# A change to a kernel

A Trainium2 kernel in Tile for eight cores. Each change is traced through the code before it is run; then its result is given, and at the end why.

## The inputs

From the reference program:

~~~python
kernel_name = 'mk_cond_seq_d2_seqx_r2_0f648b'
~~~

The reference program's inputs, by name, type and shape, before any split over the cores:

~~~text
x: bfloat16 [8, 512, 512]
fside_BxS_0: bfloat16 [8, 512]
cond_1024: bfloat16 [8, 512]
L0_cond_Wq: bfloat16 [512, 512]
L0_cond_bq: bfloat16 [512]
L0_cond_Wk: bfloat16 [512, 512]
L0_cond_bk: bfloat16 [512]
L0_cond_Wv: bfloat16 [512, 512]
L0_cond_bv: bfloat16 [512]
L0_cond_W1: bfloat16 [512, 2048]
L0_cond_b1: bfloat16 [2048]
L0_cond_W2: bfloat16 [2048, 512]
L0_cond_b2: bfloat16 [512]
L0_cond_Wc: bfloat16 [1024, 3072]
L0_cond_bc: bfloat16 [3072]
L0_cond_ln1_g: bfloat16 [512]
L0_cond_ln1_b: bfloat16 [512]
L0_cond_ln2_g: bfloat16 [512]
L0_cond_ln2_b: bfloat16 [512]
L1_cond_norm1_g: bfloat16 [512]
L1_cond_norm1_b: bfloat16 [512]
L1_cond_Wq: bfloat16 [512, 512]
L1_cond_Wk: bfloat16 [512, 512]
L1_cond_Wv: bfloat16 [512, 512]
L1_cond_Wo: bfloat16 [512, 512]
L1_cond_norm2_g: bfloat16 [512]
L1_cond_norm2_b: bfloat16 [512]
L1_cond_W1: bfloat16 [512, 2048]
L1_cond_W2: bfloat16 [2048, 512]
L1_cond_ada_W: bfloat16 [512, 3072]
L1_cond_ada_b: bfloat16 [3072]
~~~

## The kernel

This version passes the check below.

~~~python
import numpy as np
import ml_dtypes
from concourse import bass, mybir
AF = mybir.ActivationFunctionType
ALU = mybir.AluOpType
AX = mybir.AxisListType
BF = mybir.dt.bfloat16
F32 = mybir.dt.float32
I32 = mybir.dt.int32
ALL = ("core_a", "core_b", "hbm")
GROUPS = [list(range(8))]
EPS = 1e-5
def input_shard_spec():
    return {
        "x": (ALL, None, None),
        "L0_cond_Wc": (None, ALL),
        "L0_cond_bc": (ALL,),
        "L1_cond_ada_W": (None, ALL),
        "L1_cond_ada_b": (ALL,),
    }
def _constants():
    ident = np.eye(128, dtype=np.float32)
    rot = np.zeros((128, 128), np.float32)
    for h in range(4):
        for j in range(16):
            rot[32 * h + 2 * j + 1, 32 * h + j] = -1.0
            rot[32 * h + 2 * j, 32 * h + 16 + j] = 1.0
    inv = 1.0 / 10000.0 ** (np.arange(0, 32, 2, dtype=np.float32) / 32)
    fr = np.outer(np.arange(512, dtype=np.float32), inv)
    emb = np.concatenate([fr, fr], -1)
    cos = np.tile(np.cos(emb).T, (4, 1))
    sin = np.tile(np.sin(emb).T, (4, 1))
    sel = np.zeros((2, 128, 128), np.float32)
    one = np.zeros((2, 128, 32), np.float32)
    blk = np.zeros((128, 32), np.float32)
    for e in range(2):
        one[e, :, 16 * e:16 * e + 16] = 1.0
        for h in range(4):
            sel[e, 32 * h + 16 * e, 32 * h:32 * h + 32] = 1.0
    for h in range(4):
        blk[32 * h:32 * h + 32, 8 * h:8 * h + 8] = 1.0
    return np.concatenate([ident, rot, cos, sin, sel[0], sel[1], one[0], one[1], blk], 1).astype(ml_dtypes.bfloat16)
def kernel(tc, ins, outs):
    nc = tc.nc
    out = outs[0]
    V, S, G, T = nc.vector, nc.scalar, nc.gpsimd, nc.tensor
    from contextlib import ExitStack
    with ExitStack() as es:
        wp = es.enter_context(tc.sbuf_pool(name="wp", bufs=1))
        ap_ = es.enter_context(tc.sbuf_pool(name="ap", bufs=1))
        rp = es.enter_context(tc.sbuf_pool(name="rp", bufs=2))
        pp = es.enter_context(tc.psum_pool(name="pp", bufs=1))
        ps2 = es.enter_context(tc.psum_pool(name="ps2", bufs=2))
        mmn = [0]
        def mm_tile(dt=F32, shape=(128, 512), n=4):
            mmn[0] += 1
            return pp.tile(list(shape), dt, name=f"mm{mmn[0] % n}")
        cst = wp.tile([128, 1632], BF, name="cst")
        tcr = wp.tile([16, 512], BF, name="tcr")
        wc = wp.tile([128, 8, 384], BF, name="wc")
        ada = wp.tile([128, 4, 384], BF, name="ada")
        xin = wp.tile([128, 4, 512], BF, name="xin")
        b2row = wp.tile([1, 512], BF, name="b2row")
        cdr = nc.inline_tensor(_constants(), name="kconst")
        def wtile(name, kt, n, tag=None):
            return wp.tile([128, kt, n], BF, name=tag or "w_" + name)
        def wload(t, name, eng, step=None):
            kt = t.shape[1]
            src = ins[name][:, :].rearrange("(k p) n -> p k n", p=128)
            step = step or kt
            for a in range(0, kt, step):
                eng.dma_start(t[:, a:a + step, :], src[:, a:a + step, :])
            return t
        wz = ap_.tile([128, 640], BF, name="wz")
        V.memset(wz[:], 0.0)
        wzp = mm_tile()
        for i in range(14):
            T.matmul(wzp[:], wz[:, 0:128], wz[:, 128:640], start=True, stop=True)
        nc.sync.dma_start(tcr[0:8, :], ins["fside_BxS_0"][:, :])
        nc.scalar.dma_start(tcr[8:16, :], ins["cond_1024"][:, :])
        nc.sync.dma_start(cst[:, 0:128], cdr[:, 0:128])
        voff = {}
        def vload(names, nm, eng):
            rows = sum(ins[n].shape[0] // 128 for n in names)
            t = wp.tile([rows, 128], BF, name="vr" + nm)
            r = 0
            for n in names:
                k = ins[n].shape[0] // 128
                voff[n] = (nm, r)
                eng.dma_start(t[r:r + k, :], ins[n][:].rearrange("(k p) -> k p", p=128))
                r += k
            return t
        vra = vload(["L0_cond_bc", "L0_cond_ln1_g", "L0_cond_ln1_b", "L0_cond_bq", "L0_cond_bv"], "a", nc.gpsimd)
        xv = ins["x"][0, :, :].rearrange("(t p) d -> p t d", p=128)
        wcv = ins["L0_cond_Wc"][:, :].rearrange("(k p) n -> p k n", p=128)
        nc.scalar.dma_start(xin[:, 0:2, :], xv[:, 0:2, :])
        wq0 = wload(wtile("L0_cond_Wq", 4, 512), "L0_cond_Wq", nc.sync, 2)
        nc.scalar.dma_start(wc[:, 0:2, :], wcv[:, 0:2, :])
        nc.scalar.dma_start(wc[:, 2:4, :], wcv[:, 2:4, :])
        nc.sync.dma_start(wc[:, 4:6, :], wcv[:, 4:6, :])
        nc.sync.dma_start(wc[:, 6:8, :], wcv[:, 6:8, :])
        wk0 = wload(wtile("L0_cond_Wk", 4, 512), "L0_cond_Wk", nc.sync, 2)
        nc.sync.dma_start(xin[:, 2:4, :], xv[:, 2:4, :])
        wv0 = wload(wtile("L0_cond_Wv", 4, 512), "L0_cond_Wv", nc.sync, 1)
        wload(ada, "L1_cond_ada_W", nc.sync, 1)
        vrb = vload(["L1_cond_ada_b", "L0_cond_ln2_g", "L0_cond_ln2_b", "L1_cond_norm1_g", "L1_cond_norm1_b",
                     "L1_cond_norm2_g", "L1_cond_norm2_b", "L0_cond_b1"], "b", nc.sync)
        nc.sync.dma_start(b2row[:], ins["L0_cond_b2"][:].unsqueeze(0))
        w10 = wload(wtile("L0_cond_W1", 4, 2048), "L0_cond_W1", nc.sync, 1)
        nc.sync.dma_start(cst[:, 128:1632], cdr[:, 128:1632])
        w20 = wload(wtile("L0_cond_W2", 16, 512), "L0_cond_W2", nc.sync, 4)
        wq1 = wload(wtile("L1_cond_Wq", 4, 512, "w_L0_cond_Wq"), "L1_cond_Wq", nc.sync)
        wk1 = wload(wtile("L1_cond_Wk", 4, 512, "w_L0_cond_Wk"), "L1_cond_Wk", nc.sync)
        wv1 = wload(wtile("L1_cond_Wv", 4, 512, "w_L0_cond_Wv"), "L1_cond_Wv", nc.sync)
        wo1 = wload(wtile("L1_cond_Wo", 4, 512, "wc"), "L1_cond_Wo", nc.sync)
        w21 = wload(wtile("L1_cond_W2", 16, 512), "L1_cond_W2", nc.sync, 4)
        w11 = wload(wtile("L1_cond_W1", 4, 2048), "L1_cond_W1", nc.sync, 1)
        ident = cst[:, 0:128]
        rotm = cst[:, 128:256]
        cosT = cst[:, 256:768]
        sinT = cst[:, 768:1280]
        sel = [cst[:, 1280:1408], cst[:, 1408:1536]]
        onesel = [cst[:, 1536:1568], cst[:, 1568:1600]]
        blk = cst[:, 1600:1632]
        ones = ap_.tile([64, 128], BF, name="ones")
        G.memset(ones[:], 1.0)
        tcp = mm_tile(BF, (128, 4, 16))
        for i in range(4):
            T.transpose(tcp[:, i, :], tcr[:, 128 * i:128 * i + 128], ident[0:16, 0:16])
        tcT = ap_.tile([128, 4, 16], BF, name="tcT")
        V.tensor_copy(tcT[:], tcp[:])
        vcols = {}
        def vtrans(vr, nm):
            rows = vr.shape[0]
            vps = mm_tile(BF, (128, rows))
            T.transpose(vps[:], vr[:], ident[0:rows, 0:rows])
            vcols[nm] = ap_.tile([128, rows], F32, name="vcol" + nm)
            V.tensor_copy(vcols[nm][:], vps[:])
        def vc(name, k=4):
            nm, r = voff[name]
            return vcols[nm][:, r:r + k]
        def exchange(cps, bias, l):
            ccm = ap_.tile([128, 8, 3], F32, name=f"ccm{l}")
            V.tensor_tensor(ccm[:], cps[:].rearrange("p n b -> p b n"),
                            bias.unsqueeze(1).to_broadcast([128, 8, 3]), ALU.add)
            cca = ap_.tile([128, 8, 3], F32, name=f"cca{l}")
            with tc.collective(replica_groups=GROUPS, shared_outs=[cca[:]], sems=1) as cc:
                (recv,) = cc.sems
                inc = cc.remote_dma_broadcast_einops(cca[:], ccm[:], remote_sem=recv,
                                                     rearrange="R P S F -> S P R F")
                cc.wait_inc(recv, inc, acquire=[cca[:]])
            return cca
        vtrans(vra, "a")
        cps = mm_tile(F32, (128, 3, 8))
        for n in range(3):
            for k in range(8):
                T.matmul(cps[:, n, :], wc[:, k, 128 * n:128 * n + 128],
                         tcT[:, k % 4, (0 if k < 4 else 8):(8 if k < 4 else 16)],
                         start=k == 0, stop=k == 7)
        cnds = {0: exchange(cps, vc("L0_cond_bc", 3), 0)}
        def chunk(l, i):
            return cnds[l][:].rearrange("p s n -> p (s n)")[:, 4 * i:4 * i + 4]
        def affine(l, gi, bi, gname, bname, nm):
            ab = ap_.tile([128, 2, 4], F32, name="ab_" + nm)
            sc = ap_.tile([128, 4], F32, name="sc_" + nm)
            V.tensor_scalar(sc[:], chunk(l, gi), 1.0, None, ALU.add)
            V.scalar_tensor_tensor(ab[:, 0, :], sc[:], 0.0625, vc(gname), ALU.mult, ALU.mult)
            V.tensor_tensor(ab[:, 1, :], sc[:], vc(bname), ALU.mult)
            V.tensor_tensor(ab[:, 1, :], ab[:, 1, :], chunk(l, bi), ALU.add)
            return ab
        def ln_begin():
            return rp.tile([128, 2, 2, 6], F32, name="st", bufs=3)
        def ln_end(st, nch, xs):
            mv = rp.tile([128, 2, 2], F32, name="mv")
            for t in range(2):
                V.bn_aggr(mv[:, t, :], st[:, t, 0:nch, :].rearrange("p a b -> p (a b)"))
            vh = rp.tile([128, 2], F32, name="vh")
            y = rp.tile([128, 2], F32, name="y")
            t1 = rp.tile([128, 2], F32, name="t1")
            V.tensor_scalar(vh[:], mv[:, :, 1], EPS, None, ALU.add)
            V.tensor_scalar(y[:].bitcast(I32), vh[:].bitcast(I32), -0.5, float(0x5F3759DF), ALU.mult, ALU.add)
            for c in (3.0, 12.0):
                V.tensor_tensor(t1[:], y[:], y[:], ALU.mult)
                V.tensor_tensor(t1[:], t1[:], vh[:], ALU.mult)
                V.scalar_tensor_tensor(y[:], t1[:], c, y[:], ALU.subtract, ALU.mult)
            zs = []
            for t in range(2):
                z = rp.tile([128, 512], BF, name="z", bufs=4)
                V.tensor_scalar(z[:], xs[t], mv[:, t, 0:1], y[:, t:t + 1], ALU.subtract, ALU.mult)
                zs.append(z)
            return zs
        def to_feat(zs, ab, dst, hh, n=4):
            for u in range(2):
                tp = mm_tile(BF, (128, 2, 256), n)
                for t in range(2):
                    for i in range(2):
                        T.transpose(tp[:, i, 128 * t:128 * t + 128],
                                    zs[t][:, 128 * (2 * u + i):128 * (2 * u + i) + 128], ident)
                for i in range(2):
                    f = 2 * u + i
                    d = dst[:, f, 256 * hh:256 * hh + 256]
                    if u == 0 or n < 4:
                        V.tensor_scalar(d, tp[:, i, :], ab[:, 0, f:f + 1], ab[:, 1, f:f + 1], ALU.mult, ALU.add)
                    else:
                        S.activation(d, tp[:, i, :], AF.Identity, bias=ab[:, 1, f:f + 1], scale=ab[:, 0, f:f + 1])
        def bcast(col, nm):
            cb = rp.tile([128, 4], BF, name="cb")
            V.tensor_copy(cb[:], col)
            bp = mm_tile()
            for i in range(4):
                T.matmul(bp[:, 128 * i:128 * i + 128], cb[:, i:i + 1].to_broadcast([128, 128]), ident,
                         start=True, stop=True)
            t = ap_.tile([128, 512], BF, name=nm)
            S.copy(t[:], bp[:])
            return t
        zs0 = []
        for hh in range(2):
            st = ln_begin()
            for t in range(2):
                V.bn_stats(st[:, t, 0, :], xin[:, 2 * hh + t, :])
            zs0.append(ln_end(st, 1, [xin[:, 2 * hh + t, :] for t in range(2)]))
        def wtrans(w, nm):
            wt = ap_.tile([128, 4, 512], BF, name=nm)
            for j in range(4):
                tp = mm_tile(BF, (128, 4, 128))
                for i in range(4):
                    T.transpose(tp[:, i, :], w[:, i, 128 * j:128 * j + 128], ident)
                (V.tensor_copy if j % 2 == 0 else S.copy)(wt[:, j, :], tp[:].rearrange("p a b -> p (a b)"))
            return wt
        wqT = wtrans(wq0, "wqT")
        wkT = wtrans(wk0, "wkT")
        bqc = ap_.tile([128, 4], BF, name="bqc")
        V.tensor_copy(bqc[:], vc("L0_cond_bq"))
        mw = ap_.tile([128, 4, 512], BF, name="mw")
        for i in range(4):
            mp = mm_tile()
            for j in range(4):
                T.matmul(mp[:], wqT[:, j, 128 * i:128 * i + 128], wkT[:, j, :], start=j == 0, stop=j == 3)
            (V.tensor_copy if i % 2 == 0 else S.copy)(mw[:, i, :], mp[:])
        up = mm_tile(F32, (128, 4))
        for i in range(4):
            for j in range(4):
                T.matmul(up[:, i:i + 1], wkT[:, j, 128 * i:128 * i + 128], bqc[:, j:j + 1],
                         start=j == 0, stop=j == 3)
        uc = ap_.tile([128, 4], F32, name="uc")
        sc0 = 1.0 / float(np.sqrt(np.float32(512)))
        V.tensor_scalar(uc[:], up[:], sc0, None, ALU.mult)
        ab1 = affine(0, 1, 2, "L0_cond_ln1_g", "L0_cond_ln1_b", "l0a")
        hT = ap_.tile([128, 4, 512], BF, name="hT")
        for hh in range(2):
            to_feat(zs0[hh], ab1, hT, hh)
        gT = ap_.tile([128, 4, 512], BF, name="gT")
        for i in range(4):
            gp = mm_tile()
            for j in range(4):
                T.matmul(gp[:], mw[:, j, 128 * i:128 * i + 128], hT[:, j, :], start=j == 0, stop=j == 3)
            if i % 2 == 0:
                V.tensor_scalar(gT[:, i, :], gp[:], sc0, uc[:, i:i + 1], ALU.mult, ALU.add)
            else:
                S.activation(gT[:, i, :], gp[:], AF.Identity, bias=uc[:, i:i + 1], scale=sc0)
        a1b = bcast(chunk(0, 0), "a1b")
        abv = rp.tile([128, 4], F32, name="abv")
        V.tensor_tensor(abv[:], chunk(0, 0), vc("L0_cond_bv"), ALU.mult)
        abvb = bcast(abv[:], "abvb")
        xb = [ap_.tile([128, 512], F32, name=f"xb{t}") for t in range(4)]
        for t in range(4):
            G.tensor_tensor(xb[t][:], xin[:, t, :], abvb[:], ALU.add)
        rinv = ap_.tile([128, 4], F32, name="rinv")
        v0 = ap_.tile([128, 4, 512], BF, name="v0")
        prs = []
        def l0_scores(t):
            sp = mm_tile()
            for j in range(4):
                T.matmul(sp[:], gT[:, j, 128 * t:128 * t + 128], hT[:, j, :], start=j == 0, stop=j == 3)
            nm = rp.tile([128, 1], F32, name="nm")
            V.reduce_max(nm[:], sp[:], axis=AX.X, negate=True)
            pr = rp.tile([128, 512], BF, name="pr", bufs=4)
            rs = rp.tile([128, 1], F32, name="rs")
            S.activation(pr[:], sp[:], AF.Exp, bias=nm[:], accum_out=rs[:])
            V.reciprocal(rinv[:, t:t + 1], rs[:])
            prs.append(pr)
        def l0_v(t):
            vp = ps2.tile([128, 512], F32, name="s2")
            for j in range(4):
                T.matmul(vp[:], hT[:, j, 128 * t:128 * t + 128], wv0[:, j, :], start=j == 0, stop=j == 3)
            V.tensor_tensor(v0[:, t, :], vp[:], a1b[:], ALU.mult)
        pTs = []
        def l0_pt(t):
            tp = mm_tile(BF, (128, 4, 128))
            for k in range(4):
                T.transpose(tp[:, k, :], prs[t][:, 128 * k:128 * k + 128], ident)
            pT = ap_.tile([128, 4, 128], BF, name=f"pT{t}")
            S.copy(pT[:], tp[:])
            pTs.append(pT)
        l0_v(0)
        l0_scores(0)
        l0_v(1)
        l0_scores(1)
        l0_v(2)
        l0_scores(2)
        l0_v(3)
        l0_scores(3)
        l0_pt(0)
        l0_pt(1)
        gdum = ap_.tile([128, 1], F32, name="gdum")
        S.activation(gdum[:], prs[3][:, 0:1], AF.Gelu)
        h2T = ap_.tile([128, 4, 512], BF, name="h2T")
        def l0_pv(hh):
            st = ln_begin()
            for t in (2 * hh, 2 * hh + 1):
                op = mm_tile()
                for k in range(4):
                    T.matmul(op[:], pTs[t][:, k, :], v0[:, k, :], start=k == 0, stop=k == 3)
                V.scalar_tensor_tensor(xb[t][:], op[:], rinv[:, t:t + 1], xb[t][:], ALU.mult, ALU.add)
                V.bn_stats(st[:, t % 2, 0, :], xb[t][:])
            return ln_end(st, 1, [xb[2 * hh + t][:] for t in range(2)])
        vtrans(vrb, "b")
        ab2 = affine(0, 4, 5, "L0_cond_ln2_g", "L0_cond_ln2_b", "l0b")
        zsa = l0_pv(0)
        l0_pt(2)
        l0_pt(3)
        to_feat(zsa, ab2, h2T, 0)
        zsb = l0_pv(1)
        a2b = bcast(chunk(0, 3), "a2b")
        to_feat(zsb, ab2, h2T, 1)
        th = ap_.tile([128, 4, 8], F32, name="th")
        S.activation(th[:], tcT[:, :, 8:16], AF.Tanh, scale=0.5)
        V.tensor_scalar(th[:], th[:], 0.5, 0.5, ALU.mult, ALU.add)
        sil = ap_.tile([128, 4, 8], BF, name="sil")
        V.tensor_tensor(sil[:], th[:], tcT[:, :, 8:16], ALU.mult)
        cps1 = mm_tile(F32, (128, 3, 8))
        for n in range(3):
            for k in range(4):
                T.matmul(cps1[:, n, :], ada[:, k, 128 * n:128 * n + 128], sil[:, k, :],
                         start=k == 0, stop=k == 3)
        cnds[1] = exchange(cps1, vc("L1_cond_ada_b", 3), 1)
        h1T = ap_.tile([128, 16, 512], BF, name="h1T")
        nb1, b1o = voff["L0_cond_b1"]
        def mlp1(w, src, hh, bias):
            for f4 in range(4):
                fp = ps2.tile([128, 4, 256], F32, name="s2")
                for q in range(4):
                    f = 4 * f4 + q
                    for j in range(4):
                        T.matmul(fp[:, q, :], w[:, j, 128 * f:128 * f + 128], src[:, j, 256 * hh:256 * hh + 256],
                                 start=j == 0, stop=j == 3)
                    if bias:
                        S.activation(h1T[:, f, 256 * hh:256 * hh + 256], fp[:, q, :], AF.Gelu,
                                     bias=vcols[nb1][:, b1o + f:b1o + f + 1])
                if not bias:
                    S.activation(h1T[:, 4 * f4:4 * f4 + 4, 256 * hh:256 * hh + 256], fp[:], AF.Gelu)
        mlp1(w10, h2T, 0, True)
        mlp1(w10, h2T, 1, True)
        ab3 = affine(1, 1, 0, "L1_cond_norm1_g", "L1_cond_norm1_b", "l1a")
        ab4 = affine(1, 4, 3, "L1_cond_norm2_g", "L1_cond_norm2_b", "l1b")
        gm1 = bcast(chunk(1, 2), "gm1")
        gm2 = bcast(chunk(1, 5), "gm2")
        for k in range(4):
            G.tensor_tensor(wo1[:, k, :], wo1[:, k, :], gm1[:], ALU.mult)
        for k in range(16):
            G.tensor_tensor(w21[:, k, :], w21[:, k, :], gm2[:], ALU.mult)
        xnT = ap_.tile([128, 4, 512], BF, name="wqT")
        edum = ap_.tile([128, 1], F32, name="edum")
        v1 = ap_.tile([128, 4, 512], BF, name="wkT")
        attT = ap_.tile([128, 4, 512], BF, name="mw")
        qrT = ap_.tile([128, 4, 512], BF, name="hT")
        krT = ap_.tile([128, 4, 512], BF, name="gT")
        safe = ap_.tile([128, 6], F32, name="safe")
        sc1 = float(32 ** -0.5)
        LIM = 80.0 / sc1
        A, B, ALLC = slice(0, 256), slice(256, 512), slice(0, 512)
        def l0_mlp2(hh):
            st = ln_begin()
            for t in (2 * hh, 2 * hh + 1):
                op = mm_tile()
                T.matmul(op[:], ones[0:1, :], b2row[:], start=True, stop=False)
                for f in range(16):
                    T.matmul(op[:], h1T[:, f, 128 * t:128 * t + 128], w20[:, f, :], start=False, stop=f == 15)
                gb = rp.tile([128, 512], BF, name="gb")
                for c in range(2):
                    cs = slice(256 * c, 256 * c + 256)
                    S.activation(gb[:, cs], op[:, cs], AF.Gelu)
                    V.tensor_tensor(gb[:, cs], gb[:, cs], a2b[:, cs], ALU.mult)
                    V.tensor_tensor(xb[t][:, cs], gb[:, cs], xb[t][:, cs], ALU.add)
                    V.bn_stats(st[:, t % 2, c, :], xb[t][:, cs])
            if hh == 1:
                S.activation(edum[:], gb[:, 511:512], AF.Exp, scale=0.0)
            return ln_end(st, 2, [xb[2 * hh + t][:] for t in range(2)])
        NB = [4]
        def proj(w, g, cs, eng, dst=None):
            n = cs.stop - cs.start
            qp = mm_tile(F32, (128, n), NB[0])
            for j in range(4):
                T.matmul(qp[:], w[:, j, 128 * g:128 * g + 128], xnT[:, j, cs], start=j == 0, stop=j == 3)
            qb = dst
            if qb is None:
                qb = rp.tile([128, n], BF, name="qb", bufs=5)
                o = qb[:]
            else:
                o = qb[:, cs]
            (S.copy if eng is S else V.tensor_copy)(o, qp[:])
            return qb
        def rope(qb, dst, cs, fast):
            n = cs.stop - cs.start
            rpp = mm_tile(F32, (128, n), NB[0])
            T.matmul(rpp[:], rotm, qb[:], start=True, stop=True)
            ta = rp.tile([128, n], BF, name="ta", bufs=3)
            tb = rp.tile([128, n], BF, name="tb", bufs=3)
            E = V if fast else G
            V.tensor_tensor(tb[:], rpp[:], sinT[:, cs], ALU.mult)
            V.tensor_tensor(ta[:], qb[:], cosT[:, cs], ALU.mult)
            E.tensor_tensor(dst[:, cs], ta[:], tb[:], ALU.add)
            sq = rp.tile([128, n], BF, name="sq", bufs=3)
            if fast:
                S.activation(sq[:], dst[:, cs], AF.Square)
            else:
                G.tensor_tensor(sq[:], dst[:, cs], dst[:, cs], ALU.mult)
            return sq
        fls = {}
        def check(key, sqs, prior, col):
            n = sqs[0].shape[1]
            m = 32 * len(sqs)
            nq = mm_tile(F32, (128, n), NB[0])
            for e, sq in enumerate(sqs):
                T.matmul(nq[32 * e:32 * e + 32, :], blk, sq[:], start=True, stop=True, tile_position=(0, 32 * e))
            mx = rp.tile([m, 1], F32, name=f"mx{m}")
            V.reduce_max(mx[:], nq[0:m, :], axis=AX.X)
            fl = rp.tile([m, 1], BF, name=f"fl{key}", bufs=1)
            V.tensor_scalar(fl[:], mx[:], LIM, None, ALU.is_gt)
            fls[key] = fl
            seq = [fls[p] for p in prior] + [fl]
            for i, f in enumerate(seq):
                T.matmul(nq[:, 0:1], ones[0:f.shape[0], :], f[:], start=i == 0, stop=i == len(seq) - 1)
            V.tensor_scalar(safe[:, col:col + 1], nq[:, 0:1], 0.5, sc1, ALU.is_lt, ALU.mult)
        def vproj(t):
            vp = ps2.tile([128, 512], F32, name="s2")
            for j in range(4):
                T.matmul(vp[:], xnT[:, j, 128 * t:128 * t + 128], wv1[:, j, :], start=j == 0, stop=j == 3)
            S.copy(v1[:, t, :], vp[:])
        class St:
            pass
        H = [St(), St()]
        for h_ in H:
            h_.ps = {}
        last = St()
        def scores(hh, g, kp):
            qs = B if hh else A
            scol = {(0, 0, 0): 4, (1, 0, 0): 5, (1, 0, 1): 5}.get((hh, g, kp), g)
            pes = []
            for pr in range(2):
                sp = ps2.tile([128, 2, 2, 256], F32, name="s2")
                for kk in range(2):
                    k = 2 * kp + kk
                    for hl in range(2):
                        h = 2 * pr + hl
                        T.matmul(sp[:, hl, kk, :], krT[32 * h:32 * h + 32, g, 128 * k:128 * k + 128],
                                 qrT[32 * h:32 * h + 32, g, qs], start=True, stop=True)
                pe = rp.tile([128, 2, 2, 256], BF, name="pe", bufs=6)
                S.activation(pe[:], sp[:], AF.Exp, scale=safe[:, scol:scol + 1])
                pes.append(pe)
            last.pe = pes[1]
            return pes
        def pvsum(hh, g, kp, pes):
            e = g % 2
            hf = H[hh]
            if kp == 0:
                hf.pv = pp.tile([128, 256], F32, name="mm2")
                if e == 0:
                    hf.sm = pp.tile([128, 256], F32, name="mm3")
            for kk in range(2):
                k = 2 * kp + kk
                for h in range(4):
                    T.matmul(hf.pv[32 * h:32 * h + 32, :], v1[:, k, 128 * g + 32 * h:128 * g + 32 * h + 32],
                             pes[h // 2][:, h % 2, kk, :], start=k == 0, stop=k == 3, tile_position=(0, 32 * h))
                for h in range(4):
                    T.matmul(hf.sm[32 * h:32 * h + 32, :], onesel[e], pes[h // 2][:, h % 2, kk, :],
                             start=k == 0 and e == 0, stop=k == 3 and e == 1, tile_position=(0, 32 * h))
            if kp == 1:
                pvs = rp.tile([128, 256], F32, name="pvs", bufs=4)
                V.tensor_copy(pvs[:], hf.pv[:])
                hf.ps[g] = pvs
                if e == 1:
                    hf.sms = rp.tile([128, 256], F32, name="sms")
                    V.tensor_copy(hf.sms[:], hf.sm[:])
        def normalise(hh, p):
            hf = H[hh]
            qs = B if hh else A
            rib = rp.tile([128, 256], BF, name="rib")
            with nc.allow_low_precision(reason="softmax normaliser feeds a bf16 product"):
                V.reciprocal(rib[:], hf.sms[:])
            for gg in (2 * p, 2 * p + 1):
                bc = mm_tile(F32, (128, 256), 2)
                T.matmul(bc[:], sel[gg % 2], rib[:], start=True, stop=True)
                V.tensor_tensor(attT[:, gg, qs], hf.ps[gg][:], bc[:], ALU.mult)
        def wo(st, t, n):
            op = mm_tile(n=n)
            for g in range(4):
                T.matmul(op[:], attT[:, g, 128 * t:128 * t + 128], wo1[:, g, :], start=g == 0, stop=g == 3)
            for c in range(2):
                cs = slice(256 * c, 256 * c + 256)
                V.tensor_tensor(xb[t][:, cs], op[:, cs], xb[t][:, cs], ALU.add)
                V.bn_stats(st[:, t % 2, c, :], xb[t][:, cs])
        zs = l0_mlp2(0)
        to_feat(zs, ab3, xnT, 0)
        zs = l0_mlp2(1)
        qa, ka = proj(wq1, 0, A, S), proj(wk1, 0, A, S)
        vproj(0)
        sqa = [rope(qa, qrT[:, 0, :], A, True), rope(ka, krT[:, 0, :], A, True)]
        vproj(1)
        qkb = {1: [rp.tile([128, 512], BF, name="qb", bufs=5) for _ in range(2)]}
        proj(wq1, 1, A, S, qkb[1][0])
        proj(wk1, 1, A, S, qkb[1][1])
        check("a", sqa, [], 4)
        to_feat(zs, ab3, xnT, 1)
        P = {}
        P[0] = scores(0, 0, 0)
        sqk = rope(proj(wk1, 0, B, V), krT[:, 0, :], B, True)
        check("b", [sqk], ["a"], 0)
        P[1] = scores(0, 0, 1)
        proj(wq1, 1, B, V, qkb[1][0])
        proj(wk1, 1, B, V, qkb[1][1])
        vproj(2)
        vproj(3)
        NB[0] = 2
        def p12(g):
            qkb[g] = (proj(wq1, g, ALLC, S), proj(wk1, g, ALLC, V))
        def p34(g):
            qb, kb = qkb[g]
            qkb[g] = [rope(qb, qrT[:, g, :], ALLC, False), rope(kb, krT[:, g, :], ALLC, False)]
        def p5(g):
            check(g, qkb[g], [], g)
        def q0b():
            check("c", [rope(proj(wq1, 0, B, V), qrT[:, 0, :], B, False)], ["a", "b"], 5)
        p34(1)
        units = [(hh, g, kp) for hh in range(2) for g in range(4) for kp in range(2)]
        pre = wp.tile([128, 16, 256], BF, name="w_L0_cond_W2")
        lnA = St()
        def mlp1a(f2):
            fp = mm_tile(F32, (128, 2, 256), 2)
            for q in range(2):
                f = 2 * f2 + q
                for j in range(4):
                    T.matmul(fp[:, q, :], w11[:, j, 128 * f:128 * f + 128], h2T[:, j, 0:256],
                             start=j == 0, stop=j == 3)
            V.tensor_copy(pre[:, 2 * f2:2 * f2 + 2, :], fp[:])
        def lnstart():
            lnA.st = ln_begin()
            wo(lnA.st, 0, 2)
        def lnmid():
            wo(lnA.st, 1, 2)
            lnA.zs = ln_end(lnA.st, 2, [xb[0][:], xb[1][:]])
        fill = {
            (0, 0, 0): [lambda: p12(2)],
            (0, 0, 1): [lambda: p34(2)],
            (0, 1, 0): [lambda: p12(3)],
            (0, 1, 1): [lambda: p34(3)],
            (0, 2, 0): [lambda: normalise(0, 0)],
            (0, 2, 1): [q0b],
            (1, 0, 0): [lambda: normalise(0, 1)],
            (1, 0, 1): [lnstart],
            (1, 1, 0): [lnmid],
            (1, 2, 0): [lambda: to_feat(lnA.zs, ab4, h2T, 0, 2), lambda: normalise(1, 0), lambda: mlp1a(0)],
            (1, 2, 1): [lambda: mlp1a(1), lambda: mlp1a(2)],
            (1, 3, 0): [lambda: mlp1a(3), lambda: mlp1a(4)],
            (1, 3, 1): [lambda: mlp1a(5), lambda: mlp1a(6), lambda: mlp1a(7)],
        }
        for i, u in enumerate(units):
            if 0 < i < len(units) - 1:
                if units[i + 1][0] == 0 and units[i + 1][2] == 0:
                    p5(units[i + 1][1])
                P[i + 1] = scores(*units[i + 1])
            pvsum(*u, P.pop(i))
            for f in fill.get(u, []):
                f()
        one1 = ap_.tile([128, 1], F32, name="one1")
        S.activation(one1[:], last.pe[:, 1, 1, 255:256], AF.Identity, scale=0.0, bias=1.0)
        for f4 in range(4):
            S.activation(h1T[:, 4 * f4:4 * f4 + 4, 0:256], pre[:, 4 * f4:4 * f4 + 4, :], AF.Gelu, scale=one1[:])
        normalise(1, 1)
        st = ln_begin()
        wo(st, 2, 4)
        wo(st, 3, 4)
        zs = ln_end(st, 2, [xb[2][:], xb[3][:]])
        def mlp2(hh):
            evs = wp.tile([128, 2, 8, 512], BF, name=("w_L0_cond_W1", "w_L0_cond_W2")[hh])
            for t in (2 * hh, 2 * hh + 1):
                op = mm_tile()
                for f in range(16):
                    T.matmul(op[:], h1T[:, f, 128 * t:128 * t + 128], w21[:, f, :], start=f == 0, stop=f == 15)
                mine = ap_.tile([128, 512], BF, name=f"mine{t}")
                V.tensor_tensor(mine[:], op[:], xb[t][:], ALU.add)
                every = evs[:, t % 2, :, :]
                with tc.collective(replica_groups=GROUPS, shared_outs=[every], sems=1) as cc:
                    (recv,) = cc.sems
                    inc = cc.remote_dma_broadcast_einops(every, mine[:], remote_sem=recv,
                                                         repeat="R p f -> S p R f")
                    cc.wait_inc(recv, inc, acquire=[every])
                nc.sync.dma_start(out[:, 128 * t:128 * t + 128, :].rearrange("r p f -> p r f"), every)
        mlp2(0)
        to_feat(zs, ab4, h2T, 1)
        mlp1(w11, h2T, 1, False)
        mlp2(1)
~~~

## The check

Each version is built for the chip and then run in the instruction-level simulator with its race detector on. The run must end, and the outputs must be finite and agree with the reference within bounds. A version can fail by a data race, a semaphore race, a deadlock, NaN or inf, wrong values, a read of memory that it has not written, or a refusal by the build. The simulator fills memory that was never written with NaN and refuses most reads of bytes that still belong to an earlier tile. Tile gives a tile its slot at its first write; tiles of one tag take their slots in the order in which the code first writes them, while other ready work may be reordered; a deadlock over slots is found when the kernel is built. The race detector takes semaphore waits and drains, with what follows from them, as order. Queue order serves between TensorE's matmuls and transposes, except in the row-tile case below; on another engine it does not order a compute instruction's write after an earlier compute instruction's read, whatever the distance. It also counts as data races, when nothing orders them, two engines on one PSUM bank and 32-partition quadrant, reads included; two matmuls from different row tiles of one tiling mode into one bank and quadrant; and two Pool instructions in which different Q7 cores both read or both write the same 16 partitions, the cores being counted from each operand's start partition. A wait on an engine's compute instruction covers its earlier compute instructions. Most reads of SBUF or PSUM bytes last written under another tensor's name are refused, padding included.

## Change 1, to the kernel above

~~~diff
--- before.py
+++ after.py
@@ -365,9 +365,9 @@
         attT = ap_.tile([128, 4, 512], BF, name="mw")
         qrT = ap_.tile([128, 4, 512], BF, name="hT")
         krT = ap_.tile([128, 4, 512], BF, name="gT")
-        safe = ap_.tile([128, 6], F32, name="safe")
+        safe = ap_.tile([128, 9], F32, name="safe")
         sc1 = float(32 ** -0.5)
-        LIM = 80.0 / sc1
+        LIM = 40.0 / sc1
         A, B, ALLC = slice(0, 256), slice(256, 512), slice(0, 512)
         def l0_mlp2(hh):
             st = ln_begin()
@@ -400,37 +400,44 @@
                 o = qb[:, cs]
             (S.copy if eng is S else V.tensor_copy)(o, qp[:])
             return qb
-        def rope(qb, dst, cs, fast):
+        def rot(qb, dst, cs, eng):
             n = cs.stop - cs.start
             rpp = mm_tile(F32, (128, n), NB[0])
             T.matmul(rpp[:], rotm, qb[:], start=True, stop=True)
             ta = rp.tile([128, n], BF, name="ta", bufs=3)
             tb = rp.tile([128, n], BF, name="tb", bufs=3)
-            E = V if fast else G
+            V.tensor_tensor(ta[:], qb[:], cosT[:, cs], ALU.mult)
             V.tensor_tensor(tb[:], rpp[:], sinT[:, cs], ALU.mult)
-            V.tensor_tensor(ta[:], qb[:], cosT[:, cs], ALU.mult)
-            E.tensor_tensor(dst[:, cs], ta[:], tb[:], ALU.add)
-            sq = rp.tile([128, n], BF, name="sq", bufs=3)
-            if fast:
-                S.activation(sq[:], dst[:, cs], AF.Square)
+            eng.tensor_tensor(dst[:, cs], ta[:], tb[:], ALU.add)
+        def square(qb, eng):
+            sq = rp.tile([128, qb.shape[1]], BF, name="sq", bufs=3)
+            if eng is S:
+                S.activation(sq[:], qb[:], AF.Square)
             else:
-                G.tensor_tensor(sq[:], dst[:, cs], dst[:, cs], ALU.mult)
+                eng.tensor_tensor(sq[:], qb[:], qb[:], ALU.mult)
             return sq
+        nqs = {}
         fls = {}
-        def check(key, sqs, prior, col):
-            n = sqs[0].shape[1]
+        def norms(key, sqs):
+            n = max(sq.shape[1] for sq in sqs)
             m = 32 * len(sqs)
             nq = mm_tile(F32, (128, n), NB[0])
             for e, sq in enumerate(sqs):
-                T.matmul(nq[32 * e:32 * e + 32, :], blk, sq[:], start=True, stop=True, tile_position=(0, 32 * e))
+                w = sq.shape[1]
+                for c in range(0, n, w):
+                    T.matmul(nq[32 * e:32 * e + 32, c:c + w], blk, sq[:], start=True, stop=True,
+                             tile_position=(0, 32 * e))
             mx = rp.tile([m, 1], F32, name=f"mx{m}")
             V.reduce_max(mx[:], nq[0:m, :], axis=AX.X)
             fl = rp.tile([m, 1], BF, name=f"fl{key}", bufs=1)
             V.tensor_scalar(fl[:], mx[:], LIM, None, ALU.is_gt)
             fls[key] = fl
-            seq = [fls[p] for p in prior] + [fl]
-            for i, f in enumerate(seq):
-                T.matmul(nq[:, 0:1], ones[0:f.shape[0], :], f[:], start=i == 0, stop=i == len(seq) - 1)
+            nqs[key] = nq
+        def guard(key, keys, col):
+            nq = nqs[key]
+            for i, k in enumerate(keys):
+                f = fls[k]
+                T.matmul(nq[:, 0:1], ones[0:f.shape[0], :], f[:], start=i == 0, stop=i == len(keys) - 1)
             V.tensor_scalar(safe[:, col:col + 1], nq[:, 0:1], 0.5, sc1, ALU.is_lt, ALU.mult)
         def vproj(t):
             vp = ps2.tile([128, 512], F32, name="s2")
@@ -445,7 +452,7 @@
         last = St()
         def scores(hh, g, kp):
             qs = B if hh else A
-            scol = {(0, 0, 0): 4, (1, 0, 0): 5, (1, 0, 1): 5}.get((hh, g, kp), g)
+            scol = 8 if (hh, g, kp) == (0, 0, 0) else 4 * hh + g
             pes = []
             for pr in range(2):
                 sp = ps2.tile([128, 2, 2, 256], F32, name="s2")
@@ -503,36 +510,65 @@
         zs = l0_mlp2(0)
         to_feat(zs, ab3, xnT, 0)
         zs = l0_mlp2(1)
+        def qtile(n=512):
+            return rp.tile([128, n], BF, name=f"qb{n}", bufs=3)
+        kb, qb = {}, {}
         qa, ka = proj(wq1, 0, A, S), proj(wk1, 0, A, S)
+        sqa = [square(qa, S), square(ka, S)]
         vproj(0)
-        sqa = [rope(qa, qrT[:, 0, :], A, True), rope(ka, krT[:, 0, :], A, True)]
+        rot(qa, qrT[:, 0, :], A, V)
+        rot(ka, krT[:, 0, :], A, V)
         vproj(1)
-        qkb = {1: [rp.tile([128, 512], BF, name="qb", bufs=5) for _ in range(2)]}
-        proj(wq1, 1, A, S, qkb[1][0])
-        proj(wk1, 1, A, S, qkb[1][1])
-        check("a", sqa, [], 4)
+        kb[1] = qtile()
+        qb[1] = proj(wq1, 1, A, S)
+        proj(wk1, 1, A, S, kb[1])
+        norms("a", sqa)
+        guard("a", ["a"], 8)
         to_feat(zs, ab3, xnT, 1)
         P = {}
-        P[0] = scores(0, 0, 0)
-        sqk = rope(proj(wk1, 0, B, V), krT[:, 0, :], B, True)
-        check("b", [sqk], ["a"], 0)
-        P[1] = scores(0, 0, 1)
-        proj(wq1, 1, B, V, qkb[1][0])
-        proj(wk1, 1, B, V, qkb[1][1])
+        sqs = {}
+        def SC(hh, g, kp):
+            P[hh, g, kp] = scores(hh, g, kp)
+        def PV(hh, g, kp):
+            pvsum(hh, g, kp, P.pop((hh, g, kp)))
+        def pKQ(g):
+            kb[g] = proj(wk1, g, ALLC, V, qtile())
+            qb[g] = proj(wq1, g, A, S)
+        def sqKQ(g, eng):
+            sqs[g] = [square(kb[g], eng), square(qb[g], eng)]
+        def rKQ(g):
+            rot(kb[g], krT[:, g, :], ALLC, G)
+            rot(qb[g], qrT[:, g, :], A, G)
+        def nKQ(g):
+            norms(f"k{g}", sqs[g])
+        def gKQ(g):
+            guard(f"k{g}", [f"k{g}"], g)
+        def pQB(g):
+            qb[g] = proj(wq1, g, B, V)
+            sqs[g] = [square(qb[g], G)]
+        def rQB(g):
+            rot(qb[g], qrT[:, g, :], B, G)
+        def nQB(g):
+            norms(f"q{g}", sqs[g])
+        def gQB(g):
+            guard(f"q{g}", [f"q{g}"] + ([f"k{g}"] if g else ["a", "b"]), 4 + g)
+        SC(0, 0, 0)
+        kb0 = proj(wk1, 0, B, V)
+        sqb = [square(kb0, S)]
+        proj(wk1, 1, B, S, kb[1])
+        rot(kb0, krT[:, 0, :], B, V)
+        norms("b", sqb)
         vproj(2)
+        guard("b", ["a", "b"], 0)
+        SC(0, 0, 1)
+        sqKQ(1, S)
+        rKQ(1)
+        NB[0] = 2
         vproj(3)
-        NB[0] = 2
-        def p12(g):
-            qkb[g] = (proj(wq1, g, ALLC, S), proj(wk1, g, ALLC, V))
-        def p34(g):
-            qb, kb = qkb[g]
-            qkb[g] = [rope(qb, qrT[:, g, :], ALLC, False), rope(kb, krT[:, g, :], ALLC, False)]
-        def p5(g):
-            check(g, qkb[g], [], g)
-        def q0b():
-            check("c", [rope(proj(wq1, 0, B, V), qrT[:, 0, :], B, False)], ["a", "b"], 5)
-        p34(1)
-        units = [(hh, g, kp) for hh in range(2) for g in range(4) for kp in range(2)]
+        nKQ(1)
+        pKQ(2)
+        sqKQ(2, G)
+        gKQ(1)
         pre = wp.tile([128, 16, 256], BF, name="w_L0_cond_W2")
         lnA = St()
         def mlp1a(f2):
@@ -543,35 +579,80 @@
                     T.matmul(fp[:, q, :], w11[:, j, 128 * f:128 * f + 128], h2T[:, j, 0:256],
                              start=j == 0, stop=j == 3)
             V.tensor_copy(pre[:, 2 * f2:2 * f2 + 2, :], fp[:])
-        def lnstart():
-            lnA.st = ln_begin()
-            wo(lnA.st, 0, 2)
-        def lnmid():
-            wo(lnA.st, 1, 2)
-            lnA.zs = ln_end(lnA.st, 2, [xb[0][:], xb[1][:]])
-        fill = {
-            (0, 0, 0): [lambda: p12(2)],
-            (0, 0, 1): [lambda: p34(2)],
-            (0, 1, 0): [lambda: p12(3)],
-            (0, 1, 1): [lambda: p34(3)],
-            (0, 2, 0): [lambda: normalise(0, 0)],
-            (0, 2, 1): [q0b],
-            (1, 0, 0): [lambda: normalise(0, 1)],
-            (1, 0, 1): [lnstart],
-            (1, 1, 0): [lnmid],
-            (1, 2, 0): [lambda: to_feat(lnA.zs, ab4, h2T, 0, 2), lambda: normalise(1, 0), lambda: mlp1a(0)],
-            (1, 2, 1): [lambda: mlp1a(1), lambda: mlp1a(2)],
-            (1, 3, 0): [lambda: mlp1a(3), lambda: mlp1a(4)],
-            (1, 3, 1): [lambda: mlp1a(5), lambda: mlp1a(6), lambda: mlp1a(7)],
-        }
-        for i, u in enumerate(units):
-            if 0 < i < len(units) - 1:
-                if units[i + 1][0] == 0 and units[i + 1][2] == 0:
-                    p5(units[i + 1][1])
-                P[i + 1] = scores(*units[i + 1])
-            pvsum(*u, P.pop(i))
-            for f in fill.get(u, []):
-                f()
+        def W(t):
+            if t == 0:
+                lnA.st = ln_begin()
+            wo(lnA.st, t, 2)
+            if t == 1:
+                lnA.zs = ln_end(lnA.st, 2, [xb[0][:], xb[1][:]])
+        PV(0, 0, 0)
+        rKQ(2)
+        SC(0, 1, 0)
+        PV(0, 0, 1)
+        nKQ(2)
+        SC(0, 1, 1)
+        pKQ(3)
+        sqKQ(3, G)
+        PV(0, 1, 0)
+        gKQ(2)
+        SC(0, 2, 0)
+        rKQ(3)
+        PV(0, 1, 1)
+        nKQ(3)
+        SC(0, 2, 1)
+        normalise(0, 0)
+        PV(0, 2, 0)
+        gKQ(3)
+        pQB(0)
+        SC(0, 3, 0)
+        PV(0, 2, 1)
+        rQB(0)
+        pQB(1)
+        SC(0, 3, 1)
+        nQB(0)
+        PV(0, 3, 0)
+        rQB(1)
+        gQB(0)
+        SC(1, 0, 0)
+        nQB(1)
+        PV(0, 3, 1)
+        pQB(2)
+        SC(1, 0, 1)
+        normalise(0, 1)
+        gQB(1)
+        PV(1, 0, 0)
+        W(0)
+        SC(1, 1, 0)
+        PV(1, 0, 1)
+        W(1)
+        rQB(2)
+        SC(1, 1, 1)
+        nQB(2)
+        PV(1, 1, 0)
+        pQB(3)
+        gQB(2)
+        SC(1, 2, 0)
+        PV(1, 1, 1)
+        rQB(3)
+        to_feat(lnA.zs, ab4, h2T, 0, 2)
+        nQB(3)
+        SC(1, 2, 1)
+        gQB(3)
+        mlp1a(0)
+        PV(1, 2, 0)
+        SC(1, 3, 0)
+        normalise(1, 0)
+        mlp1a(1)
+        PV(1, 2, 1)
+        mlp1a(2)
+        SC(1, 3, 1)
+        mlp1a(3)
+        PV(1, 3, 0)
+        mlp1a(4)
+        mlp1a(5)
+        PV(1, 3, 1)
+        mlp1a(6)
+        mlp1a(7)
         one1 = ap_.tile([128, 1], F32, name="one1")
         S.activation(one1[:], last.pe[:, 1, 1, 255:256], AF.Identity, scale=0.0, bias=1.0)
         for f4 in range(4):
~~~

### Trace

1. The diff, hunk by hunk.
- `safe` grows from 6 to 9 columns, and `LIM` becomes `40.0 / sc1`.
- `rope` splits into `rot` (mm PSUM tile; tags ta, tb) and `square` (tag sq). `check` splits into `norms` (mm tile `nq`, mx, fl) and `guard` (late matmuls into column 0 of that `nq`, then a `safe` column).
- `scol` becomes 8 for the first unit, else `4 * hh + g`.
- The prologue now uses `qtile` (new tag qb512, bufs 3) and 256-wide `qb` tiles, and helpers pKQ, sqKQ, rKQ, nKQ, gKQ, pQB, rQB, nQB, gQB are defined.
- The `fill` loop is replaced by an explicit schedule of SC, PV, `normalise`, `W`, `to_feat` and `mlp1a`.

2. Limit and square. Does squaring before the rotation still bound the scores? `rotm` pairs 2j with 2j+1, while `cosT`/`sinT` repeat after 16 rows, so the result is not an isometry. Each output is x_i·cos + r_i·sin, hence its square is at most x_i² + r_i², and the sum is at most 2|x|². With |x|² at most 40/sc1 ≈ 226, the rotated norm² is at most 80/sc1, the former bound. A false flag would need a 32-wide head norm² above 226; projections of unit variance give about 32. The printed lines do not show the weights, so a little doubt stays.

3. Columns of `safe`. (0,0,0) reads column 8 from `guard("a", ["a"], 8)`. (0,0,1) reads 0 from guard b. (0,g,·) reads g from gKQ(g), called before SC(0,g,0) for g = 1, 2, 3. (1,g,·) reads 4+g: gQB(0) precedes SC(1,0,0), gQB(1) precedes SC(1,1,0), gQB(2) precedes SC(1,2,0), gQB(3) precedes SC(1,3,0). Columns 0 to 8 are all written before they are read.

4. `norms` coverage. For k1, n = 512 and m = 64. The e=0 square is 512 wide: one matmul at c=0. The e=1 square is 256 wide: c=0 and c=256, both into `nq[32:64]`. So `nq[0:64, 0:512]` is written before `reduce_max`. Does the second `start=True` harm the first? By the Trainium skill's PSUM page it clears bits over the bank and quadrant, not data, and nothing accumulates there. For q3, one 256-wide square fills `nq[0:32, 0:256]`. The guard then writes column 0 on all 128 partitions with a start on its first key. `ones` has 64 rows and the flags have 32 or 64, so the shapes fit.

5. Row tiles in `guard`. gQB(1) sends K=32 (q1), then K=64 (k1) into one bank. Both begin at partition 0, and so at row position 0; they are not different row tiles of one mode. The column tiles of `norms` use K=128 and disjoint quadrants. TensorE order then serves. `reduce_max` against the guard's write is a tracked dependency inside one tile.

6. Slots of mm0 and mm1 while `nq` stays live. Tiles between norms and guard once NB is 2:
- k1: pKQ(2), two. k2: pKQ(3), two. k3: normalise(0,0), two.
- q0: rQB(1), one. q1: pQB(2) plus normalise(0,1), three. q2: pQB(3), one. q3: none.
So in k1 the q2 projection takes the very tag that `nq` k1 holds, and it stands before gKQ(1) in the code. Is that a cycle? The guard needs only `nq`, its `fl` tiles, `ones` and a column of `safe`; it opens no new slot and reads nothing written in between. It is ready work and may go ahead of the blocked projection. For q1 the second tile after `nq` is a `bc` of normalise(0,1), and the guard again does not read it. A serial order with every guard placed right behind its norms satisfies all slots and keeps each tag's first-write order, so no cycle is forced.

7. PSUM mm2 and mm3. `rKQ(1)` still runs with NB 4; NB falls to 2 before nKQ(1). After that only `pvsum` names mm2 and mm3. PV runs g = 0..3 for hh 0, then hh 1; pv is copied at kp 1, and sm at odd g. The tag order is unchanged.

8. SBUF rings.
- pe, bufs 6: SC(0,0,0) and SC(0,0,1) hold 4; PV(0,0,0) frees 2; SC(0,1,0) returns to 4. In the middle, SC(1,0,0) follows PV(0,3,0): 4. Last, SC(1,3,1) follows PV(1,2,1): 4. `last.pe` is from that last call.
- sq, bufs 3: at most two await a norms call (q0 and q1 before nQB(0)).
- qb, 5 slots: qa, ka, qb[1] and kb0 fit, and later ones follow rot and square. qb512: exactly kb1, kb2, kb3.
- pvs, 4: normalise(0,0) precedes PV(0,2,·), and normalise(1,0) precedes PV(1,2,1).

9. Data order. kb[1] is written in A then B by S before `sqKQ(1, S)` reads all 512. rKQ(2) and rKQ(3) precede the SC calls of their g. rQB(g) precedes SC(1,g,0). `attT` half A is complete after normalise(0,1), ahead of `W(0)`. lnA.zs exists after `W(1)`, before `to_feat`, before mlp1a(0); mlp1a covers 0 to 7, so `pre` is filled. normalise(1,0) follows PV(1,1,1), which sets `sms`. Inside `proj`, `qb` is a local name, so the outer dict does not clash.

10. Engine legality. G adds ta and tb and squares bf16 SBUF tiles; PSUM `rpp` is read only by V, as a single PSUM input. All operands start at partition 0, so neither Vector quadrants nor Q7 cores differ.

11. Space, in bytes per partition, with 32-byte padding. wp: 96,960. ap_: 69,600 with `safe` at 64. rp: 45,760 with qb 2,560, qb512 3,072 and nine fl at 32. Total 212,320. The limit from the Trainium skill's SBUF page is about 208 KiB, 212,992. The growth is 512 + 96 + 32 = 640, leaving about 672. It fits, though a fixed reserve not visible here could eat the margin.

12. Weighing. No race, unwritten read or wrong index was found. The riskiest new access is the guard's late write into `nq` after its tag's next tile is already due; it closes on `T.matmul(nq[:, 0:1], ones[0:f.shape[0], :], f[:], ...`, which needs only older tiles. The residual risks are the thin SBUF margin and the scheduler's freedom in step 6. The forecast is that the version passes.

Verdict before the run: it passes the check (chance of passing: 82 in 100).

### Result

The version passed the check.

## Why change 1 passed

A near version read memory that it had not written, or went out of bounds:

~~~text
concourse.bass_interp.WorkerFailure: Worker process crashed during simulation: 1 (exit code 1), 2 (exit code 1), 3 (exit code 1), 4 (exit code 1), 5 (exit code 1), 6 (exit code 1), 7 (exit code 1), 8 (exit code 1)
Worker 1 raised RuntimeError: Attempt to read data for sbuf tensor safe_937 (id: 121) accessed memory that's uninitialized
(The other workers' errors are in this exception's `raised`, and on stderr.)
~~~

From that version to this one:

~~~diff
--- before.py
+++ after.py
@@ -558,8 +558,8 @@
         proj(wk1, 1, B, S, kb[1])
         rot(kb0, krT[:, 0, :], B, V)
+        norms("b", sqb)
         vproj(2)
-        norms("b", sqb)
+        guard("b", ["a", "b"], 0)
         SC(0, 0, 1)
-        guard("b", ["a", "b"], 0)
         sqKQ(1, S)
         rKQ(1)
~~~

The easiest place to break was the order of each `guard` against the `scores` call that reads its column of `safe`. `scores` takes `scale=safe[:, scol:scol + 1]`, and `safe` is written one column at a time by the last line of `guard`. Tile tracks dependencies in code order, so a read placed before the write gets no wait on it.

In the near version `SC(0, 0, 1)` stood before `guard("b", ["a", "b"], 0)`. For (0,0,1), `scol` is `4 * hh + g` = 0. Column 0 had no earlier writer: before it only `guard("a", ["a"], 8)` had run, and that fills column 8. The Exp activation therefore read uninitialized bytes, which is the fault that the message reports for `safe_937`. The message gives no column, but the only `safe` write that the repair moves is `guard("b", ["a", "b"], 0)`, now ahead of `SC(0, 0, 1)`, and the repaired version passed, so the column is 0.

Here `guard("b", ["a", "b"], 0)` comes before `SC(0, 0, 1)`, and `norms("b", sqb)` before that guard supplies its `nq` and flag. The other columns hold too: gKQ(1) to gKQ(3) precede the SC(0,g,0) calls, and gQB(0) to gQB(3) precede the SC(1,g,0) calls. The deciding rule, that memory never written may as a rule not be read, comes from the check and the message.

On a chip. No chip run of this version is shown, and a pass in the simulator leaves that open.

The trace in hindsight. Step 3 decided it: its "(0,0,1) reads 0 from guard b" is the order that the near version broke.

Step 6's counts hold: for q1, between nQB(1) and gQB(1) stand pQB(2), one tile, and normalise(0,1), two, so three is right; its "k1: pKQ(2), two" and the rest also recount correctly. Step 7 is false in "After that only `pvsum` names mm2 and mm3": after the last PV, `wo(st, 2, 4)`, `wo(st, 3, 4)`, the last `to_feat` and `mlp2` rotate over all four mm tags again. That tail is not changed by the diff, so the tag order that step 7 gives for the PV calls stands. Step 8's counts hold: four `pe` tiles at most after each SC listed.

Step 12 ranked the late write into `nq` as riskiest; the near run shows the `safe` column order was the more fragile place.

The pass settles the doubts on the 226 limit for these inputs, the slot order of step 6 and the SBUF margin of step 11, where the exact total was not confirmed.

To carry over. When a schedule is rewritten by hand and a small tile is filled a column at a time, list for each reader the column it takes and check that the call that writes that column stands earlier in the code.
